# A change to a kernel

A Trainium2 kernel in raw Bass. Each change is traced through the code before it is run; then its result is given, and at the end why.

## The inputs

From the reference program:

~~~python
kernel_name = 'mk_xattn_ffn_d2_seqx_r4_407cd9'
~~~

The reference program's inputs, by name, type and shape:

~~~text
x: float32 [2, 1024, 256]
ctx_1024: float32 [2, 77, 256]
L0_xattn_w_q: float32 [256, 256]
L0_xattn_w_kv: float32 [256, 32]
L0_xattn_w_concat: float32 [256, 256]
L0_ffn_router_w: float32 [8, 256]
L0_ffn_gate_w: float32 [8, 1024, 256]
L0_ffn_up_w: float32 [8, 1024, 256]
L0_ffn_down_w: float32 [8, 256, 1024]
L1_xattn_Wq: float32 [256, 256]
L1_xattn_bq: float32 [256]
L1_xattn_Wk: float32 [256, 256]
L1_xattn_bk: float32 [256]
L1_xattn_Wv: float32 [256, 256]
L1_xattn_bv: float32 [256]
L1_ffn_gate_w: float32 [8, 256]
L1_ffn_w1: float32 [8, 256, 256]
L1_ffn_w2: float32 [8, 256, 256]
L1_ffn_w3: float32 [8, 256, 256]
L1_ffn_w1s: float32 [1, 256, 256]
L1_ffn_w2s: float32 [1, 256, 256]
L1_ffn_w3s: float32 [1, 256, 256]
~~~

## The kernel

This version passes the check below. Parts that the changes do not touch are left out, as marked.

~~~python
import numpy as np
import concourse.bass as bass
from concourse import mybir
from contextlib import ExitStack
P = 128
D = 256
KC = D // P
BATCH, SEQ, NKEY = 2, 1024, 77
NT = BATCH * SEQ // P
GT = 4
NG = NT // GT
GW = GT * P
HEADS, DH = 16, 16
UH = 8
UW = UH * NKEY
HB = UW // 2
NW = -(-UW // P)
VW = DH + 2
WINH = 3
KP = NKEY + 1
E = 8
FT = 256
ST = (NT * P * 2 + E * (FT - 1)) // FT
SH = ST * 2
ROWS = NT * P + 2 * P
F0, F1 = 1024, 256
G0 = F0 // (2 * P)
WB = 1024
NB0 = 6
EPS = 1e-5
class Count:
    def __init__(self, sem):
        self.sem, self.base, self.n, self.start = sem, 0, 0, 0
    def up(self, k=1):
        self.n += k
        return self.base + self.n
    def now(self):
        return self.base + self.n
    def enter(self, i, per, first=0):
        self.start = self.base + self.n
        self.per, self.base, self.n = per, (i - first) * per + self.start, 0
    def leave(self, trips):
        assert self.n == self.per, (self.n, self.per)
        self.base, self.n = self.start + trips * self.per, 0
def build_program(nc, A):
    f32, f32r, bf16, i32 = (mybir.dt.float32, mybir.dt.float32r, mybir.dt.bfloat16, mybir.dt.int32)
    ALU, ACT, AX = mybir.AluOpType, mybir.ActivationFunctionType, mybir.AxisListType
    ds = bass.ds
    ctx = ExitStack()
    with ctx:
        sem = lambda name: ctx.enter_context(nc.semaphore(name))
        kblk_d = nc.dram_tensor("kblk_d", [BATCH, P, UW], f32).ap()
        vblk_d = nc.dram_tensor("vblk_d", [BATCH, NW * P, UH * VW], f32).ap()
        xn_d = nc.dram_tensor("xn_d", [NT * P, D], f32).ap()
        xm_d = nc.dram_tensor("xm_d", [NT * P, D], f32).ap()
        res_d = nc.dram_tensor("res_d", [ROWS, D], f32).ap()
        out_d = A["out"]
        def sb(name, shape, dt=f32, stack=ctx):
            return stack.enter_context(nc.sbuf_tensor(name, shape, dt))
        ident = sb("ident", [P, P])
# ... lines 61 to 92 left out
        def norm_set(n):
            d = {k: sb(f"{k}_{n}", shape, dt) for k, shape, dt in (
                ("st", [P, GT, 6], f32), ("mv", [P, GT, 2], f32), ("rs", [P, GT], f32), ("x", [P, GT, D], f32),
                ("t_hi", [P, KC, GW], f32r), ("t_lo", [P, KC, GW], f32r))}
            d.update({k: sem(f"n{n}_{k}") for k in ("var", "rstd", "xn", "mm", "hi", "lo")})
            return d
        na, nb = norm_set("a"), norm_set("b")
# ... lines 100 to 139 left out
        a_cur = sb("a_cur", [P, GT, D], f32, a0)
# ... lines 141 to 183 left out
        ps = ctx.enter_context(nc.psum_tensor("ps", [P, 8, 512], f32))
        x_first, x_in, c_in, w_in0, wc_in, l1_in, ws_in = sem("x_first"), sem("x_in"), sem("c_in"), sem("w_in0"), sem("wc_in"), sem("l1_in"), sem("ws_in")
# ... lines 186 to 196 left out
        ac_ok, at_mm, at_hi, at_lo, cc_mm, x1_ok, x1_st, xn_st, xm_st = (sem(n) for n in (
            "ac_ok", "at_mm", "at_hi", "at_lo", "cc_mm", "x1_ok", "x1_st", "xn_st", "xm_st"))
        lg_mm, lg_ok = sem("lg_mm"), sem("lg_ok")
        def route_sems(n):
            return {k: sem(f"r{n}_{k}") for k in ("sub", "exp", "msk", "mm", "place", "ohb", "oha", "inv", "eid", "tab")}
# ... lines 202 to 204 left out
        x2_in = sem("x2_in")
# ... lines 206 to 209 left out
        def ffn_sems(n):
            return {k: sem(f"f{n}_{k}") for k in ("idx", "w_hi", "w_lo", "xt_mm", "xt_hi", "xt_lo", "gu_mm",
                                                  "silu", "h_mul", "h_hi", "h_lo", "d_mm", "y_ok", "y_st")}
# ... lines 213 to 219 left out
        def mm(out, w, x, start, stop):
            return nc.tensor.matmul(out, w, x, start=start, stop=stop, skip_group_check=True)
        def mm3(out, pairs):
            for n, (wh, wl, xh, xl) in enumerate(pairs):
                mm(out, wh, xh, n == 0, False)
                mm(out, wh, xl, False, False)
                last = mm(out, wl, xh, False, n == len(pairs) - 1)
            return last
        def win(j):
            return min(P * j, UW - P)
        def head(j):
            return min(win(j) // NKEY, UH - WINH)
        def group(t, g):
            return t[:, ds(g * GT, GT), :]
        def rows(t, g):
            return t[ds(g * GW, GW), :].rearrange("(t p) d -> p t d", p=P)
        def batch_of(g):
            assert NG // BATCH == 2 and BATCH == 2
            return g // (NG // BATCH) if isinstance(g, int) else BATCH - 1
        def b_tile(a, n=E):
            return a.rearrange("p (t o) -> p t o", o=1).to_broadcast([P, a.shape[1], n])
        def b_row(a, n):
            return a.rearrange("p (o e) -> p o e", o=1).to_broadcast([P, n, a.shape[1]])
        def q_rows(g):
            return (na, nb)[g % 2]
        def q_bank(g):
            return (2, 6)[g % 2]
        def alone(engine):
            engine.sem_inc(passed, 1)
        @block.sync
        def _(sp):
            def load_x(g):
                sp.dma_start(x_all[:, g * GT:(g + 1) * GT, :], A["x"][:, g * GT:(g + 1) * GT, :]
                             ).then_inc(x_in if g else x_first, 16)
            sp.dma_start(ctxT[:, :, :], A["ctxT"]).then_inc(c_in, 16)
            sp.dma_start(wkv[:, :, :], A["wkv"]).then_inc(c_in, 16)
# ... lines 256 to 298 left out
            def load0(t, first=False):
                e = sp.value_load(eid[0][0:1, ds(t, 1)], min_val=0, max_val=E - 1)
                for b in range(NB0):
                    if not first:
                        sp.wait_ge(f0["w_lo"], (t - 1) * NB0 + b + 1)
                    sp.dma_start(wr[:, b, :], A["w0"][ds(e * (NB0 * P) + b * P, P), :]).then_inc(w_in[b], 16)
# ... lines 305 to 310 left out
            for g in range(NG):
                sp.dma_start(group(x_all, g), rows(res_d, g)).then_inc((x_first, x_in)[g] if g < 2 else x2_in, 16)
            with sp.Fori(0, NG) as g:
                sp.wait_ge(nb["xn"], NG + g + 1)
# ... lines 315 to 319 left out
            def load1(t, p, first=False):
                e = sp.value_load(eid[1][0:1, ds(t, 1)], min_val=0, max_val=E - 1)
                for b, (name, n, lo) in enumerate((("w1gu", WB, f1["w_lo"]), ("w1d", WB // 2, wd_lo))):
                    if not first:
                        sp.wait_ge(lo, t - 1)
                    sp.dma_start(wr[:, 2 * p + b, 0:n], A[name][ds(e * P, P), :]).then_inc(w_in[2 * p + b], 16)
# ... lines 326 to 337 left out
        def _(pool):
            g = nc.gpsimd
            ch = Count(pool_ch)
            def link(ins):
                ins.then_inc(ch.sem, 1)
                pool.wait_ge(ch.sem, ch.up())
            def root(n, k):
                pool.wait_ge(n["var"], k + 1)
                alone(pool)
                link(g.tensor_scalar(n["rs"][:, :], n["mv"][:, :, 1], EPS, None, ALU.add))
                g.tensor_tensor(n["rs"][:, :], n["rs"][:, :], mhalf[:, :], ALU.pow).then_inc(n["rstd"], 1)
# ... lines 349 to 371 left out
            g.iota(iota_m[:, :, :], pattern=[[0, ST + 1], [1, E]], base=0, channel_multiplier=0, **io)
            g.iota(pad_row[:, :, :], pattern=[[0, ST], [P, 2]], base=NT * P, channel_multiplier=1, **io).then_inc(const_ok, 1)
            with pool.Fori(1, NG) as gr:
                ch.enter(gr, 1, 1)
                root(na, gr)
                ch.leave(NG - 1)
            def copy_q(i, u, first=False):
                if not first:
                    pool.wait_ge(s_mm, 2 * i + u - 1)
                g.tensor_copy(qc[u][:, :, :], q_all[:, 2 * u:2 * u + 2, ds(i * P, P)]).then_inc(q_cp, 1)
# ... lines 382 to 393 left out
            def weigh_one_hots(n, r):
                for h in range(2):
                    pool.wait_ge(r["place"], h + 1)
                    ts = slice(h * NT // 2, (h + 1) * NT // 2)
                    for c in range(2):
                        for k, val in enumerate((tok1[:, ts], s_hi32[:, c, ts])[:1 if n == 0 else 2]):
                            ins = g.tensor_tensor(oha[:, c, ts, k, :], oh_a[:, c, ts, :], b_tile(val, SH), ALU.mult)
                    ins.then_inc(r["oha"], 1)
            def indices(idx, dst, src, t):
                g.tensor_copy(dst, src[:, ds(2 * t, 2)]).then_inc(idx.sem, 1)
                pool.wait_ge(idx.sem, idx.up())
            def gather(src, p, s):
                for half in range(2):
                    alone(pool)
                    pool.indirect_dma_start(xr[:, p, half, :], None, src,
                                            bass.IndirectOffsetOnAxis(ap=gidx[:, p, half:half + 1], axis=0)
                                            ).then_inc(s, 16)
            def scatter_add(dst, p, f):
                for half in range(2):
                    alone(pool)
                    pool.indirect_dma_start(dst, bass.IndirectOffsetOnAxis(ap=sidx[:, p, half:half + 1], axis=0),
                                            ye[:, p, half, :], None, compute_op=ALU.add).then_inc(f["y_st"], 16)
# ... lines 416 to 421 left out
            def fetch0(t, first=False):
                if not first:
                    pool.wait_ge(x0_in, 32 * t)
                    pool.wait_ge(f0["xt_mm"], t)
                indices(idx, gidx[:, 0, :], gat[0], t)
                gather(xn_d, 0, x0_in)
            def add0(t, first=False):
                if not first:
                    pool.wait_ge(f0["y_st"], 32 * t)
                indices(idx, sidx[:, 0, :], sca[0], t)
                pool.wait_ge(f0["y_ok"], 2 * t + 2)
                scatter_add(res_d, 0, f0)
# ... lines 434 to 456 left out
            def fetch1(i, p, first=False):
                t = 2 * i + p
                if not first:
                    pool.wait_ge(x1_in[p], 32 * i)
                    pool.wait_ge(f1["xt_mm"], t - 1)
                indices(idx, gidx[:, p, :], gat[1], t)
                gather(xm_d, p, x1_in[p])
            def add1(i, p, first=False):
                t = 2 * i + p
                indices(idx, sidx[:, p, :], sca[1], t)
                pool.wait_ge(f1["y_ok"], 2 * t + 2)
                if not first:
                    pool.wait_ge(f1["y_st"], 32 * t)
                scatter_add(out_d, p, f1)
# ... lines 471 to 488 left out
        def _(act):
            s = nc.scalar
            def copy(o, i):
                return s.activation(o, i, ACT.Copy)
            def split_hi(n, k, b0, to=None):
                for c in range(KC):
                    act.wait_ge(n["mm"], KC * k + c + 1)
                    copy((to or n)["t_hi"][:, c, :], ps[:, b0 + c, :]).then_inc(n["hi"], 1)
            act.wait_ge(w_in0, 16)
            copy(wq_hi[:, :, :], wraw[:, :, :]).then_inc(ws0_hi, 1)
            split_hi(na, 0, 0, q_rows(0))
            split_hi(na, 1, 0, q_rows(1))
            for g in range(NG):
                if g == NG - 2:
                    act.wait_ge(kv_ld, 32)
                    copy(k_hi[:, :, :], kraw[:, :, :]).then_inc(kv_hi, 1)
                    copy(v_hi[:, :, :, :], vraw[:, :, :, :]).then_inc(kv_hi, 1)
                for c in range(KC):
                    act.wait_ge(q_mm, KC * g + c + 1)
                    copy(q_all[:, 2 * c, g * GW:(g + 1) * GW], ps[:, q_bank(g) + c, :]).then_inc(q_hi, 1)
                if g < NG - 2:
                    split_hi(na, g + 2, 0, q_rows(g + 2))
            def step(n, u, prev=True, cur=True):
                if prev:
                    act.wait_ge(pt0_mm, n)
                    copy(pt_hi[:, 0:3, :], ps[:, 4, 0:3 * P]).then_inc(pt_hs, 1)
                if cur:
                    act.wait_ge(mt_mm, n + 1)
                    copy(mT[:, u, :], ps[0:UH, 5, 3 * P:4 * P]).then_inc(mt_ok, 1)
                if prev:
                    act.wait_ge(pt1_mm, n)
                    copy(pt_hi[:, 3:5, :], ps[:, 5, 0:2 * P]).then_inc(pt_hs, 1)
                if cur:
                    act.wait_ge(sh_mm, n + 1)
                    s.activation(pb_[:, u, :].rearrange("p (a n) -> p a n", a=2),
                                 ps[:, 2 * u:2 * u + 2, 0:HB], ACT.Exp, scale=DH ** -0.5).then_inc(s_exp, 1)
            step(0, 0, prev=False)
            act.wait_ge(v1_mm, 1)
            copy(vp_hi[:, :, :], ps[0:NKEY, 4, :].rearrange("p (b n) -> p b n", b=BATCH)).then_inc(vg_hi, 1)
            act.wait_ge(g_mm, KC)
            for c in range(KC):
# ... lines 530 to 532 left out
            act.wait_ge(wc_in, 32)
            copy(wc_hi[:, :, :], wraw2[:, :, :]).then_inc(ws0_hi, 1)
            copy(rw_hi[:, :, :, :], rw[:, :, :, :]).then_inc(ws0_hi, 1)
            with act.Fori(1, NT) as i:
                step(2 * i, 0)
                step(2 * i + 1, 1)
            step(2 * NT, 0, cur=False)
            act.wait_ge(a_ok, 2 * GT)
            def copy_a(g):
                copy(a_cur[:, :, :], group(a_all, g)).then_inc(ac_ok, 1)
            def copy_logits(k, bank_):
                act.wait_ge(lt_mm, k + 1)
                copy(lgT[:, :], ps[0:E, bank_, :]).then_inc(lt_cp, 1)
            def project(g, cur=True, prev=True, more=True, last=True):
                if cur:
                    for c in range(KC):
                        act.wait_ge(at_mm, KC * g + c + 1)
                        copy(na["t_hi"][:, c, :], ps[:, c, :]).then_inc(at_hi, 1)
                    if more:
                        copy_a(g + 1)
                if last:
                    copy_logits(g - 2, 6)
                if prev:
                    split_hi(nb, g - 1, 4)
            copy_a(0)
            act.wait_ge(a_ok, 2 * NT)
            alone(act)
            project(0, prev=False, last=False)
            project(1, last=False)
            with act.Fori(2, NG - 1) as g:
                project(g)
            project(NG - 1, more=False)
            project(NG, cur=False)
            project(NG + 1, cur=False, prev=False)
            def route(r):
                act.wait_ge(r["sub"], 1)
                s.activation(pr[:, :, :], pr[:, :, :], ACT.Exp).then_inc(r["exp"], 1)
            route(r0)
            def w0_hi(t, b):
                act.wait_ge(w_in[b], 16 * (t + 1))
                copy(w_hi[:, b, :], wr[:, b, :]).then_inc(f0["w_hi"], 1)
            def x_hi(f, t, p=0):
                act.wait_ge(f["xt_mm"], t + 1)
                copy(xe_hi[:, p, :, :].rearrange("p c n -> p (c n)"), ps[:, 6 + p, :]).then_inc(f["xt_hi"], 1)
            def tile0(t, first=False, more=True):
                for q in range(G0):
                    act.wait_ge(f0["gu_mm"], G0 * t + q + 1)
# ... lines 580 to 582 left out
                    act.wait_ge(f0["h_mul"], G0 * t + q + 1)
                    copy(h_hi[:, q, :, :].rearrange("p c n -> p (c n)"), hf[:, q % 2, :]).then_inc(f0["h_hi"], 1)
                if more:
                    w0_hi(t + 1, G0 - 1)
# ... lines 587 to 606 left out
            act.wait_ge(ws_in, 16)
            copy(ws_hi[:, :, :, :], wsr).then_inc(wss_hi, 1)
            def group1(g, a=True, b=True, c=True, d=True):
                bt = batch_of(g)
# ... lines 611 to 621 left out
                if a:
                    act.wait_ge(p1_mm, g + 1)
                    copy(pt1_hi[:, :, :].rearrange("p c n -> p (c n)"), ps[0:NKEY, 1, :]).then_inc(p1_hs, 1)
                if not a:
                    copy_logits(2 * NG - 1, 2)
# ... lines 627 to 633 left out
                if b:
                    for i in range(KC):
                        act.wait_ge(shf_ok, KC * (g - 1) + i + 1)
                        copy(hs_hi[:, i, :], hfs[:, i, :]).then_inc(sh_hi, 1)
            split_hi(na, NG, 0)
            group1(0, b=False, d=False)
# ... lines 640 to 644 left out
            def w1_hi(i, p, b):
                act.wait_ge(w_in[2 * p + b], 16 * (ST + i + 1))
                n = WB if b == 0 else WB // 2
                copy(w_hi[:, 2 * p + b, 0:n], wr[:, 2 * p + b, 0:n]).then_inc((f1["w_hi"], wd_hi)[b], 1)
            def scale1(i, p):
                act.wait_ge(x1_in[p], 32 * (i + 1))
                alone(act)
                s.activation(xr[:, p, 0, :], xr[:, p, 0, :], ACT.Copy, scale=score[:, ds(4 * i + 2 * p, 1)]
                             ).then_inc(x_sc[0], 1)
            def y1(t, p, first=False):
                if not first:
                    act.wait_ge(f1["y_st"], 32 * (t - 1))
                for half in range(2):
                    act.wait_ge(f1["d_mm"], 2 * t + half + 1)
                    copy(ye[:, p, half, :], ps[:, 4 + half, 0:D]).then_inc(f1["y_ok"], 1)
            def tile1(i, p, x1=True, x2=True, x3=True, prev=1):
                t, o = 2 * i + p, 1 - p
                act.wait_ge(f1["gu_mm"], t + 1)
# ... lines 663 to 665 left out
                act.wait_ge(f1["h_mul"], t + 1)
                copy(h_hi[:, p, :, :].rearrange("p c n -> p (c n)"), hf[:, p, :]).then_inc(f1["h_hi"], 1)
                if x2:
                    w1_hi(i + 1, p, 0)
# ... lines 670 to 697 left out
        def _(dve):
            v = nc.vector
            ch = Count(dve_ch)
            def link(ins):
                ins.then_inc(ch.sem, 1)
                dve.wait_ge(ch.sem, ch.up())
            def sub(o, a, b):
                return v.tensor_tensor(o, a, b, ALU.subtract)
            def statistics(n, src):
                alone(dve)
                for j in range(GT):
                    ins = v.bn_stats(n["st"][:, j, :], src(j))
                link(ins)
                alone(dve)
                for j in range(GT):
                    ins = v.bn_aggr(n["mv"][:, j, :], n["st"][:, j, :])
                ins.then_inc(n["var"], 1)
            def normalise(n, k, src):
                dve.wait_ge(n["rstd"], k + 1)
                for j in range(GT):
                    ins = v.tensor_scalar(n["x"][:, j, :], src(j), n["mv"][:, j, 0:1], n["rs"][:, j:j + 1],
                                          ALU.subtract, ALU.mult)
                ins.then_inc(n["xn"], 1)
            def split_lo(n, k, b0, to=None):
                d = to or n
                for c in range(KC):
                    dve.wait_ge(n["hi"], KC * k + c + 1)
                    sub(d["t_lo"][:, c, :], ps[:, b0 + c, :], d["t_hi"][:, c, :]).then_inc(n["lo"], 1)
            def tile_of(g):
                return lambda j: x_all[:, ds(g * GT + j, 1), :].rearrange("p a d -> p (a d)")
            dve.wait_ge(x_first, 16)
# ... lines 729 to 740 left out
            dve.wait_ge(ws0_hi, 1)
            sub(wq_lo[:, :, :], wraw[:, :, :], wq_hi[:, :, :]).then_inc(ws0_lo, 1)
            def next_rows(g):
                dve.wait_ge(na["mm"], KC * g)
                normalise(na, g, tile_of(g))
            dve.wait_ge(x_in, 16 * (NG - 1))
            statistics(na, tile_of(1))
            split_lo(na, 0, 0, q_rows(0))
            next_rows(1)
            for g in range(NG):
# ... lines 751 to 756 left out
                if g == NG - 2:
                    dve.wait_ge(kv_hi, 2)
                    sub(k_lo[:, :, :], kraw[:, :, :], k_hi[:, :, :]).then_inc(kv_lo, 1)
                    sub(v_lo[:, :, :, :], vraw[:, :, :, :], v_hi[:, :, :, :]).then_inc(kv_lo, 1)
                for c in range(KC):
                    dve.wait_ge(q_hi, KC * g + c + 1)
                    sub(q_all[:, 2 * c + 1, g * GW:(g + 1) * GW], ps[:, q_bank(g) + c, :], q_all[:, 2 * c, g * GW:(g + 1) * GW]
                        ).then_inc(q_lo, 1)
            def top_of(n, u):
                dve.wait_ge(s_mm, n + 1)
                v.tensor_reduce(m_u[:, u, :].rearrange("p (a h) -> p a h", a=2),
                                ps[:, 2 * u:2 * u + 2, 0:HB].rearrange("p a (h k) -> p a h k", k=NKEY),
                                AX.X, ALU.max).then_inc(s_max, 1)
            def step(n, u, i1, prev=True, nxt=True):
                w = 1 - u
                if prev:
                    dve.wait_ge(pt_hs, 2 * n - 1)
                    sub(pt_lo[:, 0:3, :], ps[:, 4, 0:3 * P].rearrange("p (c n) -> p c n", c=3), pt_hi[:, 0:3, :]).then_inc(pt_ls, 1)
                    dve.wait_ge(pt_hs, 2 * n)
                    sub(pt_lo[:, 3:5, :], ps[:, 5, 0:2 * P].rearrange("p (c n) -> p c n", c=2), pt_hi[:, 3:5, :]).then_inc(pt_ls, 1)
                if nxt:
                    top_of(n + 1, w)
                if prev:
                    dve.wait_ge(pv_mm, n)
                    o = ps[:, 6 + w, 0:UH * VW].rearrange("p (h c) -> p h c", c=VW)
                    link(v.reciprocal(rden[:, w, :], o[:, :, DH:DH + 1].rearrange("p h c -> p (h c)")))
                    v.tensor_tensor(a_all[:, ds(i1, 1), w * P:(w + 1) * P].rearrange("p a (h c) -> p (a h) c", c=DH),
                                    o[:, :, 0:DH], rden[:, w, :].rearrange("p (h o) -> p h o", o=1).to_broadcast([P, UH, DH]),
                                    ALU.mult).then_inc(a_ok, 1)
            top_of(0, 0)
            step(0, 0, 0, prev=False)
            dve.wait_ge(vg_hi, 1)
            sub(vp_lo[:, :, :], ps[0:NKEY, 4, :].rearrange("p (b n) -> p b n", b=BATCH), vp_hi[:, :, :]).then_inc(vg_lo, 1)
            dve.wait_ge(vg_hi, 1 + KC)
            for c in range(KC):
# ... lines 792 to 798 left out
            step(1, 1, 0)
            dve.wait_ge(ws0_hi, 3)
            sub(wc_lo[:, :, :], wraw2[:, :, :], wc_hi[:, :, :]).then_inc(ws0_lo, 1)
            sub(rw_lo[:, :, :, :], rw[:, :, :, :], rw_hi[:, :, :, :]).then_inc(ws0_lo, 1)
            with dve.Fori(1, NT - 1) as i:
                ch.enter(i, 2, 1)
                step(2 * i, 0, i - 1)
                step(2 * i + 1, 1, i)
                ch.leave(NT - 2)
            step(2 * NT - 2, 0, NT - 2)
            step(2 * NT - 1, 1, NT - 1, nxt=False)
            step(2 * NT, 0, NT - 1, nxt=False)
            def project(g, cur=True, prev=True, last=True):
                if cur:
                    for c in range(KC):
                        dve.wait_ge(at_hi, KC * g + c + 1)
                        sub(na["t_lo"][:, c, :], ps[:, c, :], na["t_hi"][:, c, :]).then_inc(at_lo, 1)
                if prev:
                    dve.wait_ge(x1_ok, 2 * g)
                    statistics(nb, tile_of(g - 1))
                    if last:
                        dve.wait_ge(xn_st, 16 * (g - 1))
                    normalise(nb, g - 1, tile_of(g - 1))
                if last:
                    dve.wait_ge(lg_mm, g - 1)
                    v.tensor_copy(group(lg, g - 2), ps[:, 6, 0:GT * E].rearrange("p (t e) -> p t e", e=E)
                                  ).then_inc(lg_ok, 1)
                if cur:
                    for h in range(2):
                        dve.wait_ge(cc_mm, 2 * g + h + 1)
                        x2t = x_all[:, ds(g * GT + 2 * h, 2), :]
                        v.tensor_tensor(x2t, ps[:, 2 + h, :].rearrange("p (t d) -> p t d", t=2), x2t, ALU.add
                                        ).then_inc(x1_ok, 1)
                if prev:
                    split_lo(nb, g - 1, 4)
            project(0, prev=False, last=False)
            project(1, last=False)
            with dve.Fori(2, NG) as g:
                ch.enter(g, 1, 2)
                project(g)
                ch.leave(NG - 2)
            project(NG, cur=False)
            dve.wait_ge(lg_mm, NG)
            v.tensor_copy(lg[:, (NG - 1) * GT:NG * GT, :], ps[:, 6, 0:GT * E].rearrange("p (t e) -> p t e", e=E)
                          ).then_inc(lg_ok, 1)
            s_lo32 = s_lo[:, :, :].bitcast(f32)
            def choose(n, r):
                link(v.tensor_reduce(mx[:, :], lg[:, :, :], AX.X, ALU.max))
                sub(pr[:, :, :], lg[:, :, :], b_tile(mx[:, :])).then_inc(r["sub"], 1)
                dve.wait_ge(r["exp"], 1)
                link(v.tensor_reduce(mx[:, :], pr[:, :, :], AX.X, ALU.add))
                link(v.reciprocal(mx[:, :], mx[:, :]))
                link(v.tensor_tensor(pr[:, :, :], pr[:, :, :], b_tile(mx[:, :]), ALU.mult))
# ... lines 852 to 913 left out
            def mean_weights():
                dve.wait_ge(ws_mm, 1)
                link(v.tensor_scalar(d_e[:, :], n_e[:, :], 1.0, None, ALU.max))
                link(v.reciprocal(d_e[:, :], d_e[:, :]))
                link(v.tensor_tensor(mw_e[:, :], ps[:, 7, 0:E], d_e[:, :], ALU.mult))
                link(v.tensor_tensor(cmp_m[:, :, :], iota_m[:, :, :], b_tile(eid_f[:, :]), ALU.is_equal))
                link(v.tensor_tensor(cmp_m[:, :, :], cmp_m[:, :, :], b_row(mw_e[:, :], ST + 1), ALU.mult))
                v.tensor_reduce(mw_t[:, :], cmp_m[:, :, :], AX.X, ALU.add).then_inc(mw_ok, 1)
            def tables(n, r):
                parts = 1 if n == 0 else 3
                dve.wait_ge(r["inv"], 1)
                link(v.tensor_copy(inv[:, 0:parts, :], ps[:, 2, 0:parts * SH].rearrange("p (k a) -> p k a", k=parts)))
                v.tensor_scalar(gat[n][:, :], inv[:, 0, :], -1.0, 0.0, ALU.add, ALU.max).then_inc(r["tab"], 1)
                if n == 1:
                    v.tensor_tensor(score[:, :], inv[:, 1, :], inv[:, 2, :], ALU.add)
                v.tensor_scalar(gat_f[:, :], inv[:, 0, :], -1.0, 0.0, ALU.add, ALU.max)
                link(v.tensor_scalar(inv[:, 0, :], inv[:, 0, :], 0.0, None, ALU.is_equal))
                link(v.tensor_tensor(inv[:, 0, :], inv[:, 0, :], pad_row[:, :, :].rearrange("p t h -> p (t h)"), ALU.mult))
                v.tensor_tensor(sca[n][:, :], gat_f[:, :], inv[:, 0, :], ALU.add).then_inc(r["tab"], 1)
# ... lines 933 to 936 left out
            def w0_lo(t, b):
                dve.wait_ge(f0["w_hi"], NB0 * t + b + 1)
                sub(w_lo[:, b, :], wr[:, b, :], w_hi[:, b, :]).then_inc(f0["w_lo"], 1)
            def x_lo(f, t, p=0):
                dve.wait_ge(f["xt_hi"], t + 1)
                sub(xe_lo[:, p, :, :].rearrange("p c n -> p (c n)"), ps[:, 6 + p, :],
                    xe_hi[:, p, :, :].rearrange("p c n -> p (c n)")).then_inc(f["xt_lo"], 1)
            def tile0(t, more=True):
                for q in range(G0):
                    dve.wait_ge(f0["silu"], G0 * t + q + 1)
# ... lines 947 to 965 left out
            dve.wait_ge(wss_hi, 1)
            sub(ws_lo[:, :, :, :], wsr, ws_hi[:, :, :, :]).then_inc(wss_lo, 1)
            def gated(g, i):
                dve.wait_ge(ss_ok, KC * (g - 1) + i + 1)
                v.tensor_tensor(hfs[:, i, :], ps[:, 5 + 2 * i, :], sgs[:, i, :], ALU.mult).then_inc(shf_ok, 1)
            def copy_logits(g):
                dve.wait_ge(lg_mm, NG + g + 1)
                v.tensor_copy(group(lg, g), ps[:, 2, 0:GT * E].rearrange("p (t e) -> p t e", e=E)).then_inc(lg_ok, 1)
            def split_gated(g):
                for i in range(KC):
                    dve.wait_ge(sh_hi, KC * (g - 1) + i + 1)
                    sub(hs_lo[:, i, :], hfs[:, i, :], hs_hi[:, i, :]).then_inc(sh_lo, 1)
            def group1(g, a=True, b=True, c=True, d=True):
                if b and d:
                    copy_logits(g - 2)
                if b:
                    if d:
                        dve.wait_ge(xm_st, 16 * (g - 1))
                    normalise(nb, NG + g - 1, tile_of(g - 1))
                if a:
                    dve.wait_ge(l_mm, g + 1)
                    link(v.tensor_reduce(m1[:, :], ps[:, 0, 0:GT * KP].rearrange("p (t k) -> p t k", k=KP)[:, :, 0:NKEY],
                                         AX.X, ALU.max))
                    v.tensor_scalar(m1[:, :], m1[:, :], -(D ** -0.5), None, ALU.mult).then_inc(l_max, 1)
                def add_shared(h):
                    dve.wait_ge(sd_mm, 2 * (g - 2) + h + 1)
                    x2t = x_all[:, ds((g - 2) * GT + 2 * h, 2), :]
                    v.tensor_tensor(x2t, ps[:, 6 + h, :].rearrange("p (t d) -> p t d", t=2), x2t, ALU.add
                                    ).then_inc(so_ok, 1)
                if b:
                    split_lo(nb, NG + g - 1, 2)
                if d:
                    add_shared(0)
                    add_shared(1)
                if a:
                    dve.wait_ge(l_exp, GT * (g + 1))
                    dve.wait_ge(p1_hs, g + 1)
                    sub(pt1_lo[:, :, :].rearrange("p c n -> p (c n)"), ps[0:NKEY, 1, :],
                        pt1_hi[:, :, :].rearrange("p c n -> p (c n)")).then_inc(p1_ls, 1)
                    link(v.reciprocal(den1[:, :], den1[:, :]))
                if c:
                    dve.wait_ge(x2_in if b else x_in, 16 * (NG - 2) if b else 16 * NG)
                    statistics(na, tile_of(g + 1))
                if b and a:
                    gated(g, 0)
                if a:
                    for j in range(GT):
                        dve.wait_ge(o1_mm, GT * g + 2 * (j // 2) + 2)
                        xt = tile_of(g)(j)
                        v.scalar_tensor_tensor(xt, ps[:, j // 2, (j % 2) * D:(j % 2 + 1) * D], den1[:, j:j + 1], xt,
                                               ALU.mult, ALU.add).then_inc(x3_ok, 1)
                if c:
                    normalise(na, NG + g + 1, tile_of(g + 1))
                if a:
                    dve.wait_ge(x3_ok, GT * (g + 1))
                    statistics(nb, tile_of(g))
                if c:
                    split_lo(na, NG + g + 1, 0)
                if b and a:
                    gated(g, 1)
                if b and a:
                    split_gated(g)
                if b and not a:
                    copy_logits(g - 1)
            dve.wait_ge(x_first, 32)
            statistics(na, tile_of(0))
            normalise(na, NG, tile_of(0))
            split_lo(na, NG, 0)
            group1(0, b=False, d=False)
            group1(1, d=False)
            with dve.Fori(2, NG - 1) as g:
                ch.enter(g, 4, 2)
                group1(g)
                ch.leave(NG - 3)
# ... lines 1040 to 1048 left out
            tables(1, r1)
            def scale1(i, p):
                dve.wait_ge(x1_in[p], 32 * (i + 1))
                v.tensor_scalar(xr[:, p, 1, :], xr[:, p, 1, :], score[:, ds(4 * i + 2 * p + 1, 1)], None,
                                ALU.mult).then_inc(x_sc[1], 1)
            def w1_lo(t, p, b):
                dve.wait_ge((f1["w_hi"], wd_hi)[b], t + 1)
                n = WB if b == 0 else WB // 2
                sub(w_lo[:, 2 * p + b, 0:n], wr[:, 2 * p + b, 0:n], w_hi[:, 2 * p + b, 0:n]
                    ).then_inc((f1["w_lo"], wd_lo)[b], 1)
            def tile1(i, p, x1=True, x2=True, x3=True):
                t, o = 2 * i + p, 1 - p
                dve.wait_ge(f1["silu"], t + 1)
                v.tensor_tensor(hf[:, p, :], ps[:, 2 * p + 1, :], sg[:, p, :], ALU.mult).then_inc(f1["h_mul"], 1)
                if x2:
                    x_lo(f1, t + 2, p)
                dve.wait_ge(f1["h_hi"], t + 1)
                sub(h_lo[:, p, :, :].rearrange("p c n -> p (c n)"), hf[:, p, :],
                    h_hi[:, p, :, :].rearrange("p c n -> p (c n)")).then_inc(f1["h_lo"], 1)
                if x2:
                    w1_lo(t + 2, p, 0)
                if x1:
                    w1_lo(t + 1, o, 1)
                if x3:
                    scale1(i + 1 + p, o)
            w1_lo(0, 0, 0)
            w1_lo(1, 1, 0)
            scale1(0, 0)
            scale1(0, 1)
            x_lo(f1, 0, 0)
            w1_lo(0, 0, 1)
            x_lo(f1, 1, 1)
            scale1(1, 0)
            with dve.Fori(0, (ST - 3) // 2) as i:
                tile1(i, 0)
                tile1(i, 1)
            tile1((ST - 3) // 2, 0, x3=False)
            tile1((ST - 3) // 2, 1, x2=False, x3=False)
            tile1(ST // 2, 0, x1=False, x2=False, x3=False)
        @block.tensor
        def _(pe):
            T = nc.tensor
            def transpose_group(n, k, b0):
                pe.wait_ge(n["xn"], k + 1)
                for c in range(KC):
                    for j in range(GT):
                        ins = T.transpose(ps[:, b0 + c, j * P:(j + 1) * P], n["x"][:, j, c * P:(c + 1) * P], ident[:, :])
                    ins.then_inc(n["mm"], 1)
            def w3(wh, wl, xh, xl, cols_w, cols_x):
                return [(wh[:, c, cols_w], wl[:, c, cols_w], xh[:, c, cols_x], xl[:, c, cols_x]) for c in range(KC)]
# ... lines 1099 to 1113 left out
            def layer1_values():
                for b in range(BATCH):
                    out = ps[0:NKEY, 4, b * D:(b + 1) * D]
                    mm(out, ones[0:1, 0:NKEY], bv[:, :], True, False)
                    for c in range(KC):
                        ins = mm(out, ctxT[:, c, b * NKEY:(b + 1) * NKEY], w1v[:, c, :], False, c == KC - 1)
                ins.then_inc(v1_mm, 1)
            def layer1_keys():
                for b in range(BATCH):
                    for e in range(KC):
                        mm(ps[0:NKEY, 6, 2 * P + b:2 * P + b + 1], kpT[:, e, b * NKEY:(b + 1) * NKEY], bq[:, e:e + 1],
                           e == 0, e == KC - 1)
                for c in range(KC):
                    for e in range(KC):
                        ins = mm(ps[:, 6 + c, 0:BATCH * NKEY], w1qT[:, e, c * P:(c + 1) * P], kpT[:, e, :], e == 0, e == KC - 1)
                    ins.then_inc(g_mm, 1)
# ... lines 1130 to 1139 left out
            def scores(n, u, i):
                b = i // (NT // BATCH)
                pe.wait_ge(q_cp, n + 1)
                for half in range(2):
                    out = ps[:, 2 * u + half, 0:HB]
                    kh = k_hi[:, ds(b, 1), half * HB:(half + 1) * HB].rearrange("p a n -> p (a n)")
                    kl = k_lo[:, ds(b, 1), half * HB:(half + 1) * HB].rearrange("p a n -> p (a n)")
                    mm(out, qc[u][:, 0, :], kh, True, False)
                    mm(out, qc[u][:, 0, :], kl, False, False)
                    ins = mm(out, qc[u][:, 1, :], kh, False, False)
                ins.then_inc(s_mm, 1)
            def step(n, u, i1, i2, prev=True, cur=True, nxt=True):
                w = 1 - u
                if prev:
                    pe.wait_ge(s_exp, n)
                    for j in range(3):
                        ins = T.transpose(ps[:, 4, j * P:(j + 1) * P], pb_[:, w, win(j):win(j) + P], ident[:, :])
                    ins.then_inc(pt0_mm, 1)
                    for j in range(3, NW):
                        ins = T.transpose(ps[:, 5, (j - 3) * P:(j - 2) * P], pb_[:, w, win(j):win(j) + P], ident[:, :])
                    ins.then_inc(pt1_mm, 1)
                if cur:
                    pe.wait_ge(s_max, n + 1)
                    T.transpose(ps[0:UH, 5, 3 * P:4 * P], m_u[:, u, :], ident[:, :]).then_inc(mt_mm, 1)
                if nxt:
                    scores(n + 1, w, i2)
                if cur:
                    pe.wait_ge(mt_ok, n + 1)
                    for half in range(2):
                        ins = mm(ps[:, 2 * u + half, 0:HB], mT[:, u, :], neg_head[:, half * HB:(half + 1) * HB], False, True)
                    ins.then_inc(sh_mm, 1)
                if prev:
                    b = i1 // (NT // BATCH)
                    for j in range(NW):
                        pe.wait_ge(pt_ls, 2 * n - 1 if j < 3 else 2 * n)
                        cols = slice(head(j) * VW, (head(j) + WINH) * VW)
                        vh = v_hi[:, ds(b, 1), j, cols].rearrange("p a n -> p (a n)")
                        vl = v_lo[:, ds(b, 1), j, cols].rearrange("p a n -> p (a n)")
                        out = ps[:, 6 + w, cols]
                        mm(out, pt_hi[:, j, :], vh, j == 0, False)
                        mm(out, pt_hi[:, j, :], vl, False, False)
                        ins = mm(out, pt_lo[:, j, :], vh, False, j == NW - 1)
                    ins.then_inc(pv_mm, 1)
# ... lines 1183 to 1195 left out
            step(2 * NT - 2, 0, NT - 2, NT - 1)
            step(2 * NT - 1, 1, NT - 1, NT - 1, nxt=False)
            step(2 * NT, 0, NT - 1, NT - 1, cur=False, nxt=False)
            def logits(L, n, k, bank_):
                pe.wait_ge(n["lo"], KC * (k + 1))
                mm3(ps[0:E, bank_, :], [(rw_hi[:, L, c, :], rw_lo[:, L, c, :], n["t_hi"][:, c, :], n["t_lo"][:, c, :])
                                        for c in range(KC)]).then_inc(lt_mm, 1)
            def logits_back(L, g, bank_):
                pe.wait_ge(lt_cp, L * NG + g + 1)
                alone(pe)
                for j in range(GT):
                    ins = T.transpose(ps[:, bank_, j * E:(j + 1) * E], lgT[:, j * P:(j + 1) * P], ident[0:E, 0:E])
                ins.then_inc(lg_mm, 1)
            def project(g, cur=True, prev=True, last=True):
                if cur:
                    pe.wait_ge(ac_ok, g + 1)
                    for c in range(KC):
                        for j in range(GT):
                            ins = T.transpose(ps[:, c, j * P:(j + 1) * P], a_cur[:, j, c * P:(c + 1) * P], ident[:, :])
                        ins.then_inc(at_mm, 1)
                if last:
                    logits(0, nb, g - 2, 6)
                    if not cur:
                        logits_back(0, g - 2, 6)
                if cur:
                    pe.wait_ge(at_lo, KC * (g + 1))
                    for j in range(GT):
                        ins = mm3(ps[:, 2 + j // 2, (j % 2) * D:(j % 2 + 1) * D],
                                  [(na["t_hi"][:, c, j * P:(j + 1) * P], na["t_lo"][:, c, j * P:(j + 1) * P],
                                    wc_hi[:, c, :], wc_lo[:, c, :]) for c in range(KC)])
                        if j % 2:
                            ins.then_inc(cc_mm, 1)
                if last and cur:
                    logits_back(0, g - 2, 6)
                if prev:
                    transpose_group(nb, g - 1, 4)
            pe.wait_ge(ws0_lo, 3)
            project(0, prev=False, last=False)
            project(1, last=False)
            with pe.Fori(2, NG) as g:
                project(g)
            project(NG, cur=False)
            project(NG + 1, cur=False, prev=False)
            def count(n, r):
                pe.wait_ge(r["msk"], 1)
                m2 = msk[:, :, :].rearrange("p t e -> p (t e)")
                mm(ps[:, 0, 0:P], upperb[:, :], m2, True, True)
                mm(ps[:, 0, P:2 * P], onesb[:, :], m2, True, True).then_inc(r["mm"], 1)
            def invert(r, parts):
                for t in range(NT):
                    if t % GT == 0:
                        pe.wait_ge(r["ohb"], 2 + 2 * t // GT)
                    if t % (NT // 2) == 0:
                        pe.wait_ge(r["oha"], 1 + 2 * t // NT)
                    for c in range(2):
                        ins = mm(ps[:, 2, 0:parts * SH], ohb[:, c, t, :],
                                 oha[:, c, t, 0:parts, :].rearrange("p k a -> p (k a)"),
                                 t == 0 and c == 0, t == NT - 1 and c == 1)
                ins.then_inc(r["inv"], 1)
# ... lines 1255 to 1258 left out
            def transpose_x(f, p):
                for c in range(KC):
                    for half in range(2):
                        ins = T.transpose(ps[:, 6 + p, c * FT + half * P:c * FT + (half + 1) * P],
                                          xr[:, p, half, c * P:(c + 1) * P], ident[:, :])
                ins.then_inc(f["xt_mm"], 1)
            def transpose0(t):
                pe.wait_ge(x0_in, 32 * (t + 1))
                transpose_x(f0, 0)
            def gate_up(wb, bg, bu, p):
                for which, bk_ in ((0, bg), (1, bu)):
                    for j in range(2):
                        cols = [slice(c * 512 + which * 256 + j * P, c * 512 + which * 256 + (j + 1) * P) for c in range(KC)]
                        ins = mm3(ps[:, bk_, j * FT:(j + 1) * FT],
                                  [(w_hi[:, wb, cols[c]], w_lo[:, wb, cols[c]], xe_hi[:, p, c, :], xe_lo[:, p, c, :])
                                   for c in range(KC)])
                return ins
            def down(k, half, wb, start, stop, row=None):
                q, j = k // 2 if row is None else row, k % 2
                out, hs = ps[:, 4 + half, 0:D], slice(half * P, (half + 1) * P)
                ws = slice((k % 4) * D, (k % 4 + 1) * D)
                mm(out, h_hi[:, q, j, hs], w_hi[:, wb, ws], start, False)
                mm(out, h_hi[:, q, j, hs], w_lo[:, wb, ws], False, False)
                return mm(out, h_lo[:, q, j, hs], w_hi[:, wb, ws], False, stop)
            def tile0(t, first=False, more=True):
                pe.wait_ge(f0["xt_lo"], t + 1)
                for q in range(G0):
# ... lines 1286 to 1310 left out
                def shared(c):
                    for which in range(2):
                        ins = mm3(ps[:, 4 + 2 * c + which, :],
                                  [(ws_hi[:, which, k, c * P:(c + 1) * P], ws_lo[:, which, k, c * P:(c + 1) * P],
                                    nb["t_hi"][:, k, :], nb["t_lo"][:, k, :]) for k in range(KC)])
                    ins.then_inc(sgu_mm, 1)
                def scores():
                    pe.wait_ge(na["lo"], KC * (NG + g + 1))
                    mm3(ps[0:KP, 0, :], [(g_hi[:, c, bt, :], g_lo[:, c, bt, :], na["t_hi"][:, c, :], na["t_lo"][:, c, :])
                                         for c in range(KC)]).then_inc(st_mm, 1)
                def scores_back():
                    pe.wait_ge(st_cp, g + 1)
                    for j in range(GT):
                        ins = T.transpose(ps[:, 0, j * KP:j * KP + NKEY], sT[:, j * P:(j + 1) * P], ident[0:NKEY, 0:NKEY])
                    ins.then_inc(l_mm, 1)
                def shared_down(h):
                    if h == 0:
                        pe.wait_ge(sh_lo, KC * (g - 1))
                    for j in (2 * h, 2 * h + 1):
                        ins = mm3(ps[:, 6 + h, (j % 2) * D:(j % 2 + 1) * D],
                                  [(hs_hi[:, c, j * P:(j + 1) * P], hs_lo[:, c, j * P:(j + 1) * P],
                                    ws_hi[:, 2, c, :], ws_lo[:, 2, c, :]) for c in range(KC)])
                    ins.then_inc(sd_mm, 1)
# ... lines 1334 to 1384 left out
            def transpose1(t, p):
                for h in range(2):
                    pe.wait_ge(x_sc[h], t + 1)
                transpose_x(f1, p)
            def down1(t, p, first=False):
                pe.wait_ge(f1["h_lo"], t + 1)
                pe.wait_ge(wd_lo, t + 1)
                if not first:
                    pe.wait_ge(f1["y_ok"], 2 * t)
                for half in range(2):
                    for k in range(2):
                        ins = down(k, half, 2 * p + 1, k == 0, k == 1, row=p)
                    ins.then_inc(f1["d_mm"], 1)
            def tile1(t, p, start=False, more=True):
                pe.wait_ge(f1["xt_lo"], t + 1)
                pe.wait_ge(f1["w_lo"], t + 1)
                if not start:
                    pe.wait_ge(f1["h_mul"], t - 1)
                gate_up(2 * p, 2 * p, 2 * p + 1, p).then_inc(f1["gu_mm"], 1)
                if more:
                    transpose1(t + 2, p)
# ... lines 1406 to 1422 left out
def kernel(**inputs):
# ... lines 1424 to 1428 left out
    def parts(w):
        return w.reshape(KC, P, -1).transpose(1, 0, 2)
    def expert_up(gate, up, groups):
        w = _np.stack([gate, up], axis=1).reshape(E, 2, KC, P, groups, 2 * P)
        return w.transpose(0, 4, 3, 2, 1, 5).reshape(E, groups, P, -1)
    def expert_down(w, groups):
        return w.reshape(E, groups, -1, P, D).transpose(0, 1, 3, 2, 4).reshape(E, groups, P, -1)
# ... lines 1436 to 1457 left out
    A = {k: nc.dram_tensor(f"in_{k}", v.shape, _mybir.dt.from_np(v.dtype), kind="ExternalInput").ap()
         for k, v in arrays.items()}
    A["out"] = nc.dram_tensor("out", (ROWS, D), _mybir.dt.float32, kind="ExternalOutput").ap()
# ... lines 1461 to 1464 left out
~~~

## The check

Each version is built for the chip and then run in the instruction-level simulator with its race detector on. The run must end, and the outputs must be finite and agree with the reference within bounds. A version can fail by a data race, a semaphore race, a deadlock, NaN or inf, wrong values, a read of memory that it has not written, or a refusal by the build. The simulator fills memory that was never written with NaN and refuses most reads of bytes that still belong to an earlier tile.

## Change 1, to the kernel above

~~~diff
--- before.py
+++ after.py
@@ -543,13 +543,15 @@
             def copy_logits(k, bank_):
                 act.wait_ge(lt_mm, k + 1)
                 copy(lgT[:, :], ps[0:E, bank_, :]).then_inc(lt_cp, 1)
-            def project(g, cur=True, prev=True, more=True, last=True):
-                if cur:
-                    for c in range(KC):
-                        act.wait_ge(at_mm, KC * g + c + 1)
-                        copy(na["t_hi"][:, c, :], ps[:, c, :]).then_inc(at_hi, 1)
-                    if more:
-                        copy_a(g + 1)
+            def split_attention(g, more=True):
+                for c in range(KC):
+                    act.wait_ge(at_mm, KC * g + c + 1)
+                    copy(na["t_hi"][:, c, :], ps[:, c, :]).then_inc(at_hi, 1)
+                if more:
+                    copy_a(g + 1)
+            def project(g, prev=True, last=True, nxt=True, more=True):
+                if nxt:
+                    split_attention(g + 1, more)
                 if last:
                     copy_logits(g - 2, 6)
                 if prev:
@@ -557,13 +559,13 @@
             copy_a(0)
             act.wait_ge(a_ok, 2 * NT)
             alone(act)
+            split_attention(0)
             project(0, prev=False, last=False)
             project(1, last=False)
-            with act.Fori(2, NG - 1) as g:
-                project(g)
-            project(NG - 1, more=False)
-            project(NG, cur=False)
-            project(NG + 1, cur=False, prev=False)
+            project(2, more=False)
+            project(NG - 1, nxt=False)
+            project(NG, nxt=False)
+            project(NG + 1, prev=False, nxt=False)
             def route(r):
                 act.wait_ge(r["sub"], 1)
                 s.activation(pr[:, :, :], pr[:, :, :], ACT.Exp).then_inc(r["exp"], 1)
@@ -808,11 +810,11 @@
             step(2 * NT - 2, 0, NT - 2)
             step(2 * NT - 1, 1, NT - 1, nxt=False)
             step(2 * NT, 0, NT - 1, nxt=False)
-            def project(g, cur=True, prev=True, last=True):
-                if cur:
-                    for c in range(KC):
-                        dve.wait_ge(at_hi, KC * g + c + 1)
-                        sub(na["t_lo"][:, c, :], ps[:, c, :], na["t_hi"][:, c, :]).then_inc(at_lo, 1)
+            def split_attention(g):
+                for c in range(KC):
+                    dve.wait_ge(at_hi, KC * g + c + 1)
+                    sub(na["t_lo"][:, c, :], ps[:, c, :], na["t_hi"][:, c, :]).then_inc(at_lo, 1)
+            def project(g, cur=True, prev=True, last=True, more=True):
                 if prev:
                     dve.wait_ge(x1_ok, 2 * g)
                     statistics(nb, tile_of(g - 1))
@@ -829,14 +831,18 @@
                         x2t = x_all[:, ds(g * GT + 2 * h, 2), :]
                         v.tensor_tensor(x2t, ps[:, 2 + h, :].rearrange("p (t d) -> p t d", t=2), x2t, ALU.add
                                         ).then_inc(x1_ok, 1)
+                if cur and more:
+                    split_attention(g + 1)
                 if prev:
                     split_lo(nb, g - 1, 4)
+            split_attention(0)
             project(0, prev=False, last=False)
             project(1, last=False)
-            with dve.Fori(2, NG) as g:
+            with dve.Fori(2, NG - 1) as g:
                 ch.enter(g, 1, 2)
                 project(g)
-                ch.leave(NG - 2)
+                ch.leave(NG - 3)
+            project(NG - 1, more=False)
             project(NG, cur=False)
             dve.wait_ge(lg_mm, NG)
             v.tensor_copy(lg[:, (NG - 1) * GT:NG * GT, :], ps[:, 6, 0:GT * E].rearrange("p (t e) -> p t e", e=E)
@@ -987,6 +993,9 @@
                     link(v.tensor_reduce(m1[:, :], ps[:, 0, 0:GT * KP].rearrange("p (t k) -> p t k", k=KP)[:, :, 0:NKEY],
                                          AX.X, ALU.max))
                     v.tensor_scalar(m1[:, :], m1[:, :], -(D ** -0.5), None, ALU.mult).then_inc(l_max, 1)
+                if c:
+                    dve.wait_ge(x2_in if b else x_in, 16 * (NG - 2) if b else 16 * NG)
+                    statistics(na, tile_of(g + 1))
                 def add_shared(h):
                     dve.wait_ge(sd_mm, 2 * (g - 2) + h + 1)
                     x2t = x_all[:, ds((g - 2) * GT + 2 * h, 2), :]
@@ -1004,8 +1013,7 @@
                         pt1_hi[:, :, :].rearrange("p c n -> p (c n)")).then_inc(p1_ls, 1)
                     link(v.reciprocal(den1[:, :], den1[:, :]))
                 if c:
-                    dve.wait_ge(x2_in if b else x_in, 16 * (NG - 2) if b else 16 * NG)
-                    statistics(na, tile_of(g + 1))
+                    normalise(na, NG + g + 1, tile_of(g + 1))
                 if b and a:
                     gated(g, 0)
                 if a:
@@ -1014,15 +1022,13 @@
                         xt = tile_of(g)(j)
                         v.scalar_tensor_tensor(xt, ps[:, j // 2, (j % 2) * D:(j % 2 + 1) * D], den1[:, j:j + 1], xt,
                                                ALU.mult, ALU.add).then_inc(x3_ok, 1)
-                if c:
-                    normalise(na, NG + g + 1, tile_of(g + 1))
                 if a:
                     dve.wait_ge(x3_ok, GT * (g + 1))
                     statistics(nb, tile_of(g))
+                if b and a:
+                    gated(g, 1)
                 if c:
                     split_lo(na, NG + g + 1, 0)
-                if b and a:
-                    gated(g, 1)
                 if b and a:
                     split_gated(g)
                 if b and not a:
@@ -1067,10 +1073,10 @@
                     h_hi[:, p, :, :].rearrange("p c n -> p (c n)")).then_inc(f1["h_lo"], 1)
                 if x2:
                     w1_lo(t + 2, p, 0)
+                if x3:
+                    scale1(i + 1 + p, o)
                 if x1:
                     w1_lo(t + 1, o, 1)
-                if x3:
-                    scale1(i + 1 + p, o)
             w1_lo(0, 0, 0)
             w1_lo(1, 1, 0)
             scale1(0, 0)
@@ -1206,13 +1212,13 @@
                 for j in range(GT):
                     ins = T.transpose(ps[:, bank_, j * E:(j + 1) * E], lgT[:, j * P:(j + 1) * P], ident[0:E, 0:E])
                 ins.then_inc(lg_mm, 1)
-            def project(g, cur=True, prev=True, last=True):
-                if cur:
-                    pe.wait_ge(ac_ok, g + 1)
-                    for c in range(KC):
-                        for j in range(GT):
-                            ins = T.transpose(ps[:, c, j * P:(j + 1) * P], a_cur[:, j, c * P:(c + 1) * P], ident[:, :])
-                        ins.then_inc(at_mm, 1)
+            def transpose_attention(g):
+                pe.wait_ge(ac_ok, g + 1)
+                for c in range(KC):
+                    for j in range(GT):
+                        ins = T.transpose(ps[:, c, j * P:(j + 1) * P], a_cur[:, j, c * P:(c + 1) * P], ident[:, :])
+                    ins.then_inc(at_mm, 1)
+            def project(g, cur=True, prev=True, last=True, more=True):
                 if last:
                     logits(0, nb, g - 2, 6)
                     if not cur:
@@ -1227,13 +1233,17 @@
                             ins.then_inc(cc_mm, 1)
                 if last and cur:
                     logits_back(0, g - 2, 6)
+                if cur and more:
+                    transpose_attention(g + 1)
                 if prev:
                     transpose_group(nb, g - 1, 4)
             pe.wait_ge(ws0_lo, 3)
+            transpose_attention(0)
             project(0, prev=False, last=False)
             project(1, last=False)
-            with pe.Fori(2, NG) as g:
+            with pe.Fori(2, NG - 1) as g:
                 project(g)
+            project(NG - 1, more=False)
             project(NG, cur=False)
             project(NG + 1, cur=False, prev=False)
             def count(n, r):
~~~

### Trace

1. The diff, hunk by hunk.
 - ACT `project`: the `na["t_hi"]` copies and `copy_a` move into `split_attention(g, more)`, called for g+1 at the head of `project(g)`. Touches banks 0 and 1, `a_cur`, `at_mm`, `at_hi`, `ac_ok`.
 - ACT calls: `split_attention(0)` is added; the loop becomes explicit calls for 0, 1, 2, NG-1, NG, NG+1.
 - DVE `project`: the `na["t_lo"]` subtractions move into `split_attention`, called for g+1 after the x1 additions and before `split_lo(nb, ...)`. Touches `at_hi`, `at_lo`.
 - DVE calls: the loop is 2..NG-2, with `project(NG - 1, more=False)` after it and `ch.leave(NG - 3)`.
 - DVE `group1`: `statistics(na)`, `normalise(na)` and `gated(g, 1)` move earlier. Touches `na`, `x2_in`, `sgs`, `hfs`.
 - DVE `tile1`: `scale1` goes before `w1_lo(t + 1, o, 1)`. Touches `xr`, `x1_in`, `wd_lo`.
 - PE `project`: the transposes move into `transpose_attention(g)`, called for g+1 after `logits_back` and before `transpose_group`. Touches banks 0, 1, `ac_ok`, `at_mm`.
 - PE calls: `transpose_attention(0)` is added; the loop is 2..NG-2 with a peeled last trip.

2. Constants: NT = 2*1024/128 = 16, GT = 4, NG = 4, KC = 2. Every `Fori(2, NG - 1)` has the single trip g = 2.

3. ACT order, unrolled.
 - `copy_a(0)`: ac_ok 1.
 - `split_attention(0)`: waits at_mm 1, 2; `copy_a(1)`, ac_ok 2.
 - `project(0)`: split 1 (at_mm 3, 4), `copy_a(2)`, ac_ok 3.
 - `project(1)`: split 2 (at_mm 5, 6), `copy_a(3)`, ac_ok 4; then `split_hi(nb, 0, 4)`.
 - `project(2, more=False)`: split 3 (at_mm 7, 8); then `copy_logits(0, 6)`; then `split_hi(nb, 1, 4)`.
 - `project(3, nxt=False)`: `copy_logits(1, 6)`, `split_hi(nb, 2, 4)`, and so on.

4. PE order, unrolled.
 - `transpose_attention(0)`: at_mm 2.
 - `project(0)`: waits at_lo 2, concat matmuls 0 (cc_mm 2), transposes 1 (ac_ok 2, at_mm 4).
 - `project(1)`: at_lo 4, matmuls 1, transposes 2 (ac_ok 3, at_mm 6), `transpose_group(nb, 0, 4)`.
 - `project(2)`: `logits(0, nb, 0, 6)`, at_lo 6, matmuls 2, `logits_back(0, 0, 6)`, transposes 3 (ac_ok 4, at_mm 8), `transpose_group(nb, 1, 4)`.

5. DVE order, unrolled.
 - `split_attention(0)`: at_lo 2.
 - `project(0)`: cc_mm 1, 2, additions, split 1 (at_lo 4).
 - `project(1)`: x1_ok 2, statistics and normalise of nb for 0, cc_mm 3, 4, additions, split 2 (at_lo 6), `split_lo(nb, 0, 4)`.
 - `project(2)`: x1_ok 4, nb for 1, `dve.wait_ge(lg_mm, g - 1)` with value 1, logits copy, additions, split 3, `split_lo(nb, 1, 4)`.

6. Does the early transpose of g+1 overwrite banks 0 and 1 while group g is still read there? `pe.wait_ge(at_lo, KC * (g + 1))` precedes the matmuls of g, and so the transposes of g+1. DVE's at_lo comes after ACT's at_hi, so both readers have finished. It closes on that wait.

7. Does ACT overwrite `na["t_hi"]` for g+1 under the matmuls of g? It waits for at_mm of g+1, raised by transposes behind those matmuls on PE. The Trainium skill's page on TensorE states that matmuls start and complete in program order, and that a transpose is a matmul in transpose mode. The overwrite is ordered. `a_cur` is likewise safe: `copy_a(g + 1)` comes after both at_mm waits for g.

8. Can matmuls of g+1 hit banks 2 and 3 before DVE has added group g? at_lo for g+1 is raised by subtractions issued after those additions on DVE, and `at_lo` is awaited first. The skill's TensorE page gives VectorE a strict FIFO queue. No fault here.

9. Does everything in `project(2)` make progress? PE first needs nb["lo"] >= 2, given by DVE at the end of its `project(1)`. That needs ACT's `split_hi(nb, 0, 4)`, reached after split 2, whose at_mm 6 PE raised in `project(1)`. So logits 0 run and lt_mm becomes 1. at_lo is 6 from DVE's `project(1)`, so matmuls 2 run and cc_mm reaches 6.

10. PE now enters `logits_back(0, 0, 6)`: `pe.wait_ge(lt_cp, L * NG + g + 1)` is lt_cp >= 1. Who raises lt_cp? `copy(lgT[:, :], ps[0:E, bank_, :]).then_inc(lt_cp, 1)` in ACT's `copy_logits`, whose first call is `copy_logits(0, 6)` in `project(2)`.

11. Does ACT reach that call? Its `project` reads `if nxt: split_attention(g + 1, more)` and only afterwards `if last: copy_logits(g - 2, 6)`. With g = 2 the split is of group 3, and its first wait is `act.wait_ge(at_mm, KC * g + c + 1)` = 7.
 Only transposes 0, 1 and 2 have been issued, so at_mm is 6. The seventh increment comes from `transpose_attention(3)`, which PE issues under `if cur and more:` after `if last and cur: logits_back(0, g - 2, 6)`.
 So PE waits for lt_cp 1 from ACT, and ACT waits for at_mm 7 from PE, each ahead of the increment that the other needs.

12. Could anything else break the cycle? ACT's queue runs in order, as the same skill page says of ScalarE, so `copy_logits(0, 6)` cannot overtake split 3. PE's reordering pulls only weight loads ahead, so transposes 3 cannot overtake the wait. ACT's `project(0)` and `project(1)` have `last=False`, so lt_cp is still 0. No other printed line raises either semaphore, and the shared counts start at zero for this phase.
 DVE stops as well: it adds group 2, whose inputs are ready, only after lg_mm 1, which `logits_back` would raise. The old order had transposes 3 at the head of PE's `project(3)` and ACT's `copy_logits(0)` in `project(2)`, ahead of split 3, so no such cycle existed.

13. Remaining hunks, all later in the program. In `group1` the earlier `statistics(na)` still waits for `x2_in`/`x_in`, and `normalise` still waits for `rstd`; parts of PE's, ACT's and Pool's `group1` are left out, so their interplay is not settled here. In `tile1`, `scale1` before `w1_lo` keeps its own `x1_in` wait; the ACT, Pool and PE parts are partly left out. Neither can act before the stop found in step 11.

14. Weighing: the accesses before the stop are ordered by `at_lo` and `at_mm`, so no race precedes it. The cycle in step 11 depends on no timing, since both waits sit in fixed program order and both are reached on every schedule. The forecast is a hang in the second trip group, with PE at lt_cp >= 1 and ACT at at_mm >= 7.

Verdict before the run: it deadlocks (chance of passing: 2 in 100).

### Result

The version deadlocked.

~~~text
DeadlockException: Deadlock detected!
simulate(): machine quiescent with 24 timeline(s) still parked — deadlock:
  core 0 I-1093: parked on SemWait { wait: SyncWait { sync_type: semaphore, id: 157, ant_name: Some("at_mm"), wait_mode: sem_ge_imm, wait_value: Some(7), wait_reg: None }, receive_overhead_ns: 8 }
  core 0 I-1912: parked on SemWait { wait: SyncWait { sync_type: semaphore, id: 165, ant_name: Some("lg_mm"), wait_mode: sem_ge_imm, wait_value: Some(1), wait_reg: None }, receive_overhead_ns: 7 }
[cut]
~~~

## Trying a fix

Step 11 names this cycle. The printed at_mm line with value 7 is ACT's split of group 3; the lg_mm line with value 1 is DVE in project(2), starved behind it (step 12). PE's lt_cp wait lies in the cut part. ACT must copy logits before splitting.

~~~diff
--- before.py
+++ after.py
@@ -551,8 +551,8 @@
                     copy_a(g + 1)
             def project(g, prev=True, last=True, nxt=True, more=True):
+                if last:
+                    copy_logits(g - 2, 6)
                 if nxt:
                     split_attention(g + 1, more)
-                if last:
-                    copy_logits(g - 2, 6)
                 if prev:
                     split_hi(nb, g - 1, 4)
~~~

ACT's first copy now needs only lt_mm 1, for which project(1) already supplied nb's splits. It raises lt_cp 1, so PE passes logits_back, raises lg_mm 1 and transposes group 3, giving at_mm 7 and 8. Counts and buffers stay unchanged, and lgT is still protected by lt_mm. The remaining risk is a second fault in group1 or tile1, whose reordered DVE work meets left-out lines. Chance of passing: 88 in 100.

The patched version passed the check.

The run confirms that the ACT swap ends the deadlock, though the patched version was not run on a chip. It cures the fault and keeps every hoist; ACT gives up only its lead of the next split over `copy_logits`. "ACT must copy logits before splitting" is too strong: PE could issue `transpose_attention(g + 1)` before `logits_back` instead, untried. That PE's wait "lies in the cut part" is inferred from code.

## Why change 1 failed

The rule is that on engines which each wait in program order, an increment cannot be issued behind a wait that depends on it. It comes from the code and from the Trainium skill's PSUM page, which gives ScalarE a strict FIFO queue. Before the change, ACT's copy of the logits stood ahead of its split of the next group, which protected these lines. A chip would hang as well (not run).

The trace in hindsight. The forecast of a hang was right, and steps 10 and 11 decided it. Step 14's words "in the second trip group" are loose: the stop is in `project(2)`, the third call. The patched version keeps all hunks of change 1 apart from the order of two calls in ACT's `project`, and passes. The doubt left in step 13 about the `group1` and `tile1` reorders, which rested partly on left-out lines, is so settled for the simulator only. The ordering argued in steps 6 to 8 was tested at most up to the cycle in the failing run; the patched version ran through the whole phase with the race detector on and no race was reported.

To carry over. When work for the next group is hoisted on two engines that exchange semaphores, place each engine's waits and increments of the first full trip side by side: here ACT moved the split of g + 1 ahead of `copy_logits(g - 2, 6)`, while PE put the transposes of g + 1 behind the `lt_cp` wait.
